# Two-block attention recommender scoring last positions against every item

A Trainium2 kernel in raw Bass, and a series of changes to it. Each change is traced through the code, then its result is given.

The kernel handles `STEPS` steps of `U` = 4 groups; in each step Pool gathers item embeddings into `emb` by indirect DMA, eight gathers per group. Positions are added into `placed_emb`, DVE masks and normalises the result into `seq` and `xn`, and a gain product goes to `xg`, whose row sums give the query mask. PE does transposes and products in eight PSUM banks, which ACT and DVE empty, for one full attention block and a second one kept to the last position. Afterwards the item table is loaded over `emb` in chunks of 1000 columns, split into bf16 parts and multiplied with the final vectors. Raw semaphores order everything, mostly with counts of the form `i * U + u + 1`.

## The inputs

The reference program's inputs, by name, type and shape:

~~~text
r_input_ids: int32 [512, 64]
L0_rec_item_emb: float32 [25001, 64]
L0_rec_pos_emb: float32 [64, 64]
L0_rec_ln1_g: float32 [2, 64]
L0_rec_ln1_b: float32 [2, 64]
L0_rec_Wq: float32 [2, 64, 64]
L0_rec_bq: float32 [2, 64]
L0_rec_Wk: float32 [2, 64, 64]
L0_rec_bk: float32 [2, 64]
L0_rec_Wv: float32 [2, 64, 64]
L0_rec_bv: float32 [2, 64]
L0_rec_ln2_g: float32 [2, 64]
L0_rec_ln2_b: float32 [2, 64]
L0_rec_W1: float32 [2, 64, 64]
L0_rec_b1: float32 [2, 64]
L0_rec_W2: float32 [2, 64, 64]
L0_rec_b2: float32 [2, 64]
L0_rec_lnf_g: float32 [64]
L0_rec_lnf_b: float32 [64]
L0_rec_out_item_emb: float32 [25000, 64]
~~~

## The kernel

This version passes the check below. Parts that the changes do not touch are left out, as marked.

~~~python
from contextlib import ExitStack
import concourse.bass as bass
from concourse import mybir
F32 = mybir.dt.float32
BF16 = mybir.dt.bfloat16
I32 = mybir.dt.int32
ALU = mybir.AluOpType
ACT = mybir.ActivationFunctionType
AX = mybir.AxisListType
P = 128
D = 64
EPS = 0.001
NEG = -2.0 ** 32
KEY_OFF = -2.0 ** 100
U = 4
J = 4
W = J * P
T = 2 * J
RSQRT_MAGIC = float(0x5F3759DF)
(VAR, VAR2, VARL, RSTD, RSTD2, RSTDL, TMP, TMP2, TMPL,
 SUM, DIF, MEAN, NMAX, ESUM, INV, XSUM, QMASK, SQ, KSUM, NST) = range(20)
ROWS = 32
# ... lines 23 to 25 left out
def build(nc, ids_tok, ids_last, item_emb, vecs, weights, pos, bv_row, ln_rows, items_t,
          ident_c, center_c, mean_c, causal_c, diag2_c, sel1_c, sel2_c, out):
    n_tiles = ids_tok.shape[1]
    STEPS = n_tiles // (U * T)
    NITEMS = items_t.shape[1]
    B = out.shape[0]
    NROW = item_emb.shape[0]
    QL = B // 2
    LC = U * J * 2
    with ExitStack() as ctx:
        def sb(name, shape, dt=F32):
            return ctx.enter_context(nc.sbuf_tensor(name, shape, dt))
        def sem(name):
            return ctx.enter_context(nc.semaphore(name))
        banks = [ctx.enter_context(nc.psum_tensor(f"bank{i}", [P, 512], F32)) for i in range(8)]
# ... lines 41 to 43 left out
        def back(stage, u):
            if stage == 0:
                return banks[4 + u]
            return banks[4 + ((stage - 1) * U + u) % 3]
# ... lines 48 to 57 left out
        wmean = sb("wmean", [P, 5])
        pos2 = sb("pos2", [P, D])
        bvr = sb("bvr", [P, D])
        gain_row = sb("gain_row", [P, D])
        bias_row = sb("bias_row", [P, D])
        bv3 = sb("bv3", [P, 3, D], BF16)
# ... lines 64 to 73 left out
        mlast = sb("mlast", [P, QL])
        emb = sb("emb", [P, U, W])
        placed_emb = sb("placed_emb", [P, U, W])
        seq = sb("seq", [P, U, W])
        seqT = sb("seqT", [P, U, W])
        KT = sb("KT", [P, U, W])
        V = sb("V", [P, U, W])
        xn = sb("xn", [P, U, W])
        xT = sb("xT", [P, U, W])
        QT = sb("QT", [P, U, W])
        att = sb("att", [P, U, W])
        PT = sb("PT", [P, U, W])
        zq = sb("zq", [P, U, W])
        xg = sb("xg", [P, U, W])
        sel1f = zq[0:U * T, :, :].rearrange("p u w -> p (u w)")
        sel2f = xg[0:U * T, 0, :]
        x2T = sb("x2T", [P, U, W])
        HT = sb("HT", [P, U, W])
# ... lines 92 to 99 left out
        xl = sb("xl", [P, 8, LC])
        QB = sb("QB", [P, U, ROWS])
        AB = sb("AB", [P, U, ROWS])
        s2 = sb("s2", [P, W])
        s2v = sb("s2v", [P, 4])
        PT2 = sb("PT2", [P, W])
        o2 = sb("o2", [P, P])
        XL = sb("XL", [P, QL])
        OT = sb("OT", [P, QL])
        s_const = sem("s_const")
        s_ids = sem("s_ids")
        s_zero = sem("s_zero")
        s_prep = sem("s_prep")
        s_idx = sem("s_idx")
        s_now = sem("s_now")
        s_gath = [sem(f"s_gath{u}") for u in range(U)]
        s_room = sem("s_room")
        s_raw = sem("s_raw")
        s_raw_dve = sem("s_raw_dve")
        s_xg_dve = sem("s_xg_dve")
        s_seq = sem("s_seq")
        s_stat = sem("s_stat")
        s_rsq = sem("s_rsq")
        s_var = sem("s_var")
        s_dif = sem("s_dif")
        s_sum = sem("s_sum")
        s_m2 = sem("s_m2")
        s_mean = sem("s_mean")
        s_shift = sem("s_shift")
        s_koff = sem("s_koff")
        s_xn = sem("s_xn")
        s_xg = sem("s_xg")
        s_xsum = sem("s_xsum")
        s_qm = sem("s_qm")
        p_seqT = sem("p_seqT")
        s_seqT = sem("s_seqT")
        p_K = sem("p_K")
        s_K = sem("s_K")
# ... lines 138 to 191 left out
        c_PT = sem("c_PT")
        c_pO = sem("c_pO")
        c_O = sem("c_O")
        c_pOT = sem("c_pOT")
        c_OT = sem("c_OT")
        za = seq[:, 0, 0:QL]
        zc = seq[:, 1, 0:QL]
        zs = seq[:, 2, 0:QL]
        zv = seq[:, 3, 0:QL]
        zr = xn[:, 0, 0:QL]
        zn = xn[:, 1, 0:QL]
        zx = xn[:, 2, 0:QL]
        zh = xn[:, 3, 0:QL]
        zy = att[:, 0, 0:QL]
        zt = x2T[:, 0, 0:QL]
        qml = att[:, 1, 0:QL]
        FT = att[:, 2, :]
        FR = att[:, 3, :]
        FM = PT[:, 0, :]
        f_hi = sb("f_hi", [P, B], BF16)
        f_mid = sb("f_mid", [P, B], BF16)
        f_hl = sb("f_hl", [P, B], BF16)
        NB = 500
        NC = 1000
        CH = NITEMS // NC
        NT = B // P
        it32 = [emb[0:D, 2 * i:2 * i + 2, :].rearrange("p a b -> p (a b)")[:, 0:NC] for i in range(2)]
        irem = xg[0:D, 0:2, :].rearrange("p a b -> p (a b)")[:, 0:NC]
        imid = sb("imid", [D, NC], BF16)
        SLOTS = 4
        ix = [sb(f"ix{i}", [P, NC], BF16) for i in range(SLOTS)]
        iy = [sb(f"iy{i}", [P, NC], BF16) for i in range(SLOTS)]
        AHEAD = 3
        FIRST = 2
        ROUNDS = (CH - FIRST - AHEAD) // SLOTS
        assert CH * NC == NITEMS and FIRST + AHEAD + ROUNDS * SLOTS == CH and CH % 2 == 1
        ost = [(KT, V, QT, HT)[i][:, 2 * k:2 * k + 2, :].rearrange("p a b -> p (a b)")[:, 0:NC]
               for k in range(2) for i in range(4)]
# ... lines 230 to 234 left out
        f_split = sem("f_split")
        i_load = [sem(f"i_load{i}") for i in range(2)]
        i_hi = sem("i_hi")
        i_rem = sem("i_rem")
        i_mid = sem("i_mid")
        i_hs = sem("i_hs")
        i_xy = sem("i_xy")
        i_mm = sem("i_mm")
        o_even = sem("o_even")
        o_odd = sem("o_odd")
        o_st = [sem(f"o_st{i}") for i in range(2)]
        block = ctx.enter_context(nc.Block())
        def v1(c, h=None):
            return vec[:, c:c + 1] if h is None else vec[D * h:D * h + D, c:c + 1]
        def tiles(buf, u):
            return buf[:, u, :].rearrange("p (t f) -> p t f", f=D)
        def spread(small):
            return small.unsqueeze(2).broadcast_to([P, T, D])
        gain_b = gain_row[:, :].unsqueeze(1).broadcast_to([P, T, D])
        pos_b = pos2[:, :].unsqueeze(1).broadcast_to([P, T, D])
        DVE_SUMS = 2
        DVE_GAINS = 3
        def summed(eng, i, u):
            if isinstance(i, int) and i < DVE_SUMS:
                eng.wait_ge(s_raw_dve, i * U + u + 1)
            else:
                eng.wait_ge(s_raw, (i - DVE_SUMS) * U + u + 1)
        def multiplied(eng, i, u):
            if isinstance(i, int) and i < DVE_GAINS:
                eng.wait_ge(s_xg_dve, i * U + u + 1)
            else:
                eng.wait_ge(s_xg, (i - DVE_GAINS) * U + u + 1)
        n_const = [0]
        n_prep = [0]
        @block.sync
        def _(sp):
            def load(dst, src):
                sp.dma_start(dst, src).then_inc(s_const, 16)
                n_const[0] += 16
            sp.dma_start(ids_i[:, :], ids_tok).then_inc(s_ids, 16)
            for h in range(2):
                load(idl_i[D * h:D * h + D, :], ids_last[h:h + 1, :].broadcast_to([D, QL]))
            load(ident[:, :], ident_c)
            load(center[:, :], center_c)
            load(mean_m[:, :], mean_c)
            load(causal[:, :], causal_c)
            load(diag2[:, :], diag2_c)
            load(sel1f, sel1_c)
            load(sel2f, sel2_c)
            for h in range(2):
                load(vec[D * h:D * h + D, :], vecs)
                load(pos2[D * h:D * h + D, :], pos)
            load(bvr[:, :], bv_row.broadcast_to([P, D]))
            load(gain_row[:, :], ln_rows[0:1, :].broadcast_to([P, D]))
            load(bias_row[:, :], ln_rows[1:2, :].broadcast_to([P, D]))
            sp.wait_ge(s_zero, 1)
            for h in range(2):
                load(wbd[D * h:D * h + D, :, D * h:D * h + D], weights)
            def store(c, k):
                for t in range(NT):
                    sp.wait_ge(o_even, (c * NT + t) + 1)
                    sp.wait_ge(o_odd, (c * NT + t) + 1)
                    sp.dma_start(out[P * t:P * t + P, bass.ds(c * NC, NC)],
                                 ost[k * NT + t]).then_inc(o_st[k], 16)
            with sp.Fori(0, CH // 2) as c2:
                store(c2 * 2, 0)
                store(c2 * 2 + 1, 1)
            store(CH - 1, 0)
            for k in range(2):
                sp.wait_ge(o_st[k], 16 * NT * ((CH + 1 - k) // 2))
        @block.gpsimd
        def _(pool):
            pool.memset(wbd[:, :, :], 0.0).then_inc(s_zero, 1)
            pool.memset(QB[:, :, :], 0.0).then_inc(s_zero, 1)
            def gather(i, u):
                if u == 0:
                    if not isinstance(i, int) or i > 0:
                        for v in range(U):
                            pool.wait_ge(s_gath[v], i * (16 * T))
                    pool.tensor_copy(idx_now[:, :], idx[:, bass.ds(i * (U * T), U * T)]).then_inc(s_now, 1)
                    pool.wait_ge(s_now, i + 1)
                if not isinstance(i, int) or i > 0:
                    summed(pool, i - 1, u)
                pool.sem_inc(s_room, 1)
                for t in range(T):
                    pool.indirect_dma_start(
                        out=emb[:, u, D * t:D * t + D], out_offset=None, in_=item_emb,
                        in_offset=bass.IndirectOffsetOnAxis(ap=idx_now[:, u * T + t:u * T + t + 1], axis=0),
                    ).then_inc(s_gath[u], 16)
            pool.wait_ge(s_idx, 1)
            pool.wait_ge(s_zero, 2)
            def gained(i):
                for u in range(U):
                    if not isinstance(i, int) or i > 0:
                        pool.wait_ge(s_xsum, (i - 1) * U + u + 1)
                    pool.wait_ge(s_xn, i * U + u + 1)
                    pool.tensor_tensor(tiles(xg, u), tiles(xn, u), gain_b, ALU.mult).then_inc(s_xg, 1)
            def placed(i, u):
                if not isinstance(i, int) or i > 0:
                    pool.wait_ge(s_seq, (i - 1) * U + u + 1)
                pool.wait_ge(s_gath[u], (i + 1) * (16 * T))
                pool.tensor_tensor(tiles(placed_emb, u), tiles(emb, u), pos_b, ALU.add).then_inc(s_raw, 1)
            for i in range(DVE_SUMS):
                for u in range(U):
                    gather(i, u)
            pool.wait_ge(s_const, n_const[0])
            for i in (2, 3, 4):
                for u in range(U):
                    gather(i, u)
                for u in range(U):
                    placed(i, u)
            gained(3)
            with pool.Fori(5, STEPS) as i:
                for u in range(U):
                    gather(i, u)
                for u in range(U):
                    placed(i, u)
                gained(i - 1)
            gained(STEPS - 1)
            def load_items(c, k, first=False):
                if not first:
                    pool.wait_ge(i_hi, c - 1)
                    pool.wait_ge(i_rem, c - 1)
                pool.dma_start(it32[k], items_t[:, bass.ds(c * NC, NC)]).then_inc(i_load[k], 16)
            pool.wait_ge(s_raw, (STEPS - DVE_SUMS) * U)
            load_items(0, 0, True)
            load_items(1, 1, True)
            with pool.Fori(1, CH // 2) as c2:
                load_items(c2 * 2, 0)
                load_items(c2 * 2 + 1, 1)
            load_items(CH - 1, 0)
        @block.vector
        def _(dve):
            step_no = n_prep
            def prep(ins):
                step_no[0] += 1
                ins.then_inc(s_prep, 1)
                dve.wait_ge(s_prep, step_no[0])
            dve.wait_ge(s_ids, 16)
            prep(dve.tensor_copy(ids_f[:, :], ids_i[:, :]))
            prep(dve.tensor_scalar(mask[:, :], ids_f[:, :], float(NROW - 1), None, ALU.not_equal))
            prep(dve.tensor_scalar(ids_n[:, :], ids_f[:, :], 0.0, float(NROW), ALU.is_lt, ALU.mult))
            prep(dve.tensor_tensor(ids_f[:, :], ids_f[:, :], ids_n[:, :], ALU.add))
            prep(dve.tensor_scalar(ids_f[:, :], ids_f[:, :], 0.0, float(NROW - 1), ALU.max, ALU.min))
            dve.tensor_copy(idx[:, :], ids_f[:, :]).then_inc(s_idx, 1)
# ... lines 380 to 385 left out
            for h in range(2):
                a, b = D * h, D * h + D
                blk = wbd[a:b, WV0, a:b]
                prep(dve.tensor_reduce(wmean[a:b, 0:1], blk, AX.X, ALU.add))
                prep(dve.tensor_scalar(wmean[a:b, 1:2], wmean[a:b, 0:1], 1.0 / D, None, ALU.mult))
                prep(dve.tensor_scalar(blk, blk, wmean[a:b, 1:2], None, ALU.subtract))
            prep(dve.tensor_reduce(wmean[:, 4:5], bias_row[:, :], AX.X, ALU.add))
            prep(dve.tensor_reduce(wmean[:, 2:3], bvr[:, :], AX.X, ALU.add))
            prep(dve.tensor_scalar(wmean[:, 3:4], wmean[:, 2:3], 1.0 / D, None, ALU.mult))
            prep(dve.tensor_scalar(bvr[:, :], bvr[:, :], wmean[:, 3:4], None, ALU.subtract))
# ... lines 396 to 400 left out
            rows = bv_rows[:, :].rearrange("p (t f) -> p t f", f=D)
            part = [bv3[:, k, :].unsqueeze(1).broadcast_to([P, T, D]) for k in range(3)]
            prep(dve.tensor_scalar(rows, part[0], ident[:, 0:1], None, ALU.mult))
            for k in (1, 2):
                prep(dve.scalar_tensor_tensor(out=rows, in0=part[k], scalar=ident[:, k:k + 1], in1=rows,
                                              op0=ALU.mult, op1=ALU.add))
            prep(dve.memset(ones3[:, :], 1.0))
            prep(dve.memset(bkrep[:, :], 0.0))
            prep(dve.tensor_scalar(bkrep[:, :], bkrep[:, :], v1(BK1), None, ALU.add))
            causal_b = causal[:, :].unsqueeze(1).broadcast_to([P, T, D])
            RSQRT = 11
            def rsqrt_chain(n, rows):
                k = [0]
                def step(ins):
                    k[0] += 1
                    ins.then_inc(s_rsq, 1)
                    dve.wait_ge(s_rsq, n * RSQRT + k[0])
                def rows_of(first):
                    return st[:, first + rows[0]:first + rows[1], :, :].rearrange("p k u t -> p (k u t)")
                v, y, t = rows_of(VAR), rows_of(RSTD), rows_of(TMP)
                step(dve.tensor_scalar(y.bitcast(I32), v.bitcast(I32), 1, None, ALU.logical_shift_right))
                step(dve.tensor_scalar(y.bitcast(I32), y.bitcast(I32), -1.0, RSQRT_MAGIC, ALU.mult, ALU.add))
                for _ in range(3):
                    step(dve.tensor_tensor(t, v, y, ALU.mult))
                    step(dve.scalar_tensor_tensor(out=t, in0=t, scalar=-0.5, in1=y, op0=ALU.mult, op1=ALU.mult))
                    step(dve.scalar_tensor_tensor(out=y, in0=t, scalar=1.5, in1=y, op0=ALU.add, op1=ALU.mult))
            def uses(i):
                return (0, 2, 3, 5)[i] if isinstance(i, int) and i < 4 else i + 3
            def flat(k):
                return st[:, k, :, :].rearrange("p u t -> p (u t)")
            def pre_seq(i):
                for u in range(U):
                    n = i * U + u
                    m = mask[:, bass.ds(n * T, T)]
                    if not isinstance(i, int) or i > 0:
                        dve.wait_ge(p_seqT, (i - 1) * U + u + 1)
                    if isinstance(i, int) and i < DVE_SUMS:
                        dve.wait_ge(s_gath[u], (i + 1) * (16 * T))
                        dve.tensor_tensor(tiles(placed_emb, u), tiles(emb, u), pos_b, ALU.add).then_inc(s_raw_dve, 1)
                    summed(dve, i, u)
                    dve.tensor_tensor(tiles(seq, u), tiles(placed_emb, u), spread(m), ALU.mult).then_inc(s_seq, 1)
            def pre_bn(i, u):
                dve.wait_ge(s_seq, i * U + u + 1)
                for t in range(T):
                    last = dve.bn_stats(stat[:, u, t, :], seq[:, u, D * t:D * t + D])
                last.then_inc(s_stat, 1)
            def pre_var(i):
                dve.wait_ge(s_stat, i * U + U)
                me, Me = stat[:, :, :, 1], stat[:, :, :, 2]
                mo, Mo = stat[:, :, :, 4], stat[:, :, :, 5]
                dve.tensor_tensor(st[:, DIF, :, :], me, mo, ALU.subtract).then_inc(s_dif, 1)
                dve.tensor_tensor(st[:, SUM, :, :], me, mo, ALU.add).then_inc(s_sum, 1)
                dve.wait_ge(s_dif, 2 * i + 1)
                dve.tensor_tensor(flat(DIF), flat(DIF), flat(DIF), ALU.mult).then_inc(s_dif, 1)
                dve.tensor_tensor(st[:, TMP, :, :], Me, Mo, ALU.add).then_inc(s_m2, 1)
                dve.wait_ge(s_sum, i + 1)
                dve.tensor_scalar(flat(MEAN), flat(SUM), 0.5, None, ALU.mult).then_inc(s_mean, 1)
                dve.wait_ge(s_dif, 2 * i + 2)
                dve.wait_ge(s_m2, 2 * i + 1)
                dve.scalar_tensor_tensor(out=flat(TMP), in0=flat(DIF), scalar=D / 4.0, in1=flat(TMP),
                                         op0=ALU.mult, op1=ALU.add).then_inc(s_m2, 1)
                dve.wait_ge(s_m2, 2 * i + 2)
                dve.tensor_scalar(flat(VAR), flat(TMP), 1.0 / D, EPS, ALU.mult, ALU.add).then_inc(s_var, 1)
                dve.wait_ge(s_var, i + 1)
            def pre_norm(i):
                dve.wait_ge(s_mean, i + 1)
                for u in range(U):
                    n = i * U + u
                    if not isinstance(i, int) or i > 0:
                        dve.wait_ge(p_xT, (i - 1) * U + u + 1)
                        multiplied(dve, i - 1, u)
                    dve.tensor_tensor(tiles(xn, u), tiles(seq, u), spread(st[:, MEAN, u, :]),
                                      ALU.subtract).then_inc(s_shift, 1)
                    dve.wait_ge(s_shift, n + 1)
                    dve.tensor_tensor(tiles(xn, u), tiles(xn, u), spread(st[:, RSTD, u, :]),
                                      ALU.mult).then_inc(s_xn, 1)
                dve.tensor_scalar(koff[:, :], flat(SUM), 0.0, KEY_OFF, ALU.is_equal, ALU.mult).then_inc(s_koff, 1)
            def front_qmask(i):
                for u in range(U):
                    if isinstance(i, int) and i < DVE_GAINS:
                        dve.wait_ge(s_xn, i * U + u + 1)
                        dve.tensor_tensor(tiles(xg, u), tiles(xn, u), gain_b, ALU.mult).then_inc(s_xg_dve, 1)
                    multiplied(dve, i, u)
                    dve.tensor_reduce(st[:, XSUM, u, :], tiles(xg, u), AX.X, ALU.add).then_inc(s_xsum, 1)
                dve.wait_ge(s_xsum, i * U + U)
                nat = st[:, XSUM, :, :].rearrange("p u (j h) -> p (u j) h", h=2)
                scl = st[:, QMASK, :, :].rearrange("p u (j s) -> p (u j) s", s=2)
                for h in range(2):
                    for s in range(2):
                        last = dve.tensor_scalar(scl[D * h:D * h + D, :, s], nat[D * s:D * s + D, :, h],
                                                 wmean[D * s:D * s + D, 4:5], 0.0, ALU.add, ALU.not_equal)
                last.then_inc(s_qm, 1)
            def front_scores(i, u):
                n = i * U + u
                dve.wait_ge(p_S, n + 1)
                if not isinstance(i, int) or i > 0:
                    dve.wait_ge(p_PT, (i - 1) * U + u + 1)
                sc = front[u][:, :].rearrange("p (t k) -> p t k", k=D)
                dve.scalar_tensor_tensor(out=tiles(att, u), in0=sc, scalar=NEG, in1=causal_b,
                                         op0=ALU.max, op1=ALU.min).then_inc(s_S, 1)
                dve.wait_ge(s_S, n + 1)
                dve.tensor_reduce(st[:, NMAX, u, :], tiles(att, u), AX.X, ALU.max,
                                  negate=True).then_inc(s_max, 1)
            def front_norm(i, u):
# ... lines 505 to 511 left out
                dve.wait_ge(s_inv, n + 1)
                dve.tensor_tensor(tiles(att, u), tiles(att, u), spread(st[:, INV, u, :]),
                                  ALU.mult).then_inc(s_P, 1)
            def back_square_sum(i, u):
                dve.wait_ge(s_sq, i * U + u + 1)
                dve.tensor_reduce(st[:, SQ, u, :], tiles(zq, u), AX.X, ALU.add).then_inc(s_ss, 1)
            def back_var(i):
                dve.wait_ge(s_ss, i * U + U)
                dve.tensor_scalar(flat(VAR2), flat(SQ), 1.0 / D, EPS, ALU.mult, ALU.add).then_inc(s_var2, 1)
                dve.wait_ge(s_var2, i + 1)
            def back_norm(i):
                for u in range(U):
                    z = back(0, u)[:, :].rearrange("p (t f) -> p t f", f=D)
                    dve.tensor_tensor(tiles(zq, u), z, spread(st[:, RSTD2, u, :]), ALU.mult).then_inc(s_zn, 1)
            def back_out(i, u):
                if not isinstance(i, int) or i > 0:
                    dve.wait_ge(c_pS, i)
                dve.wait_ge(p_Y, i * U + u + 1)
                dve.scalar_tensor_tensor(out=seq2T[:, u, :], in0=back(3, u)[:, :], scalar=v1(B20),
                                         in1=x2T[:, u, :], op0=ALU.add, op1=ALU.add).then_inc(s_seq2T, 1)
            def last_columns(i):
                dve.wait_ge(s_seq2T, i * U + U)
                cols = seq2T[:, :, :].rearrange("p u (c q) -> p u c q", q=D)[:, :, :, D - 1]
                dve.tensor_tensor(xl[:, 0, :].rearrange("p (u c) -> p u c", u=U), cols,
                                  mlast[:, bass.ds(i * LC, LC)].rearrange("p (u c) -> p u c", u=U),
                                  ALU.mult).then_inc(c_last, 1)
            def back_tokens(i, groups):
                for u in groups:
                    n = i * U + u
                    if not isinstance(i, int) or i > 0:
                        dve.wait_ge(c_pO, i)
                    dve.wait_ge(p_seq2, n + 1)
                    m = mask[:, bass.ds(n * T, T)]
                    dve.tensor_tensor(tiles(seq2, u), back(4, u)[:, :].rearrange("p (t f) -> p t f", f=D),
                                      spread(m), ALU.mult).then_inc(s_seq2, 1)
            def back_key_mask(i):
                for u in range(U):
                    dve.wait_ge(s_seq2, i * U + u + 1)
                    last = dve.tensor_reduce(st[:, KSUM, u, :], tiles(seq2, u), AX.X, ALU.add)
                last.then_inc(s_ksum2, 1)
                dve.wait_ge(s_ksum2, i + 1)
                dve.tensor_scalar(koff2[:, :], flat(KSUM), 0.0, KEY_OFF,
                                  ALU.is_equal, ALU.mult).then_inc(s_koff2, 1)
            def last_centre(i):
                dve.wait_ge(c_pc, i + 1)
                dve.tensor_copy(xl[:, 1, :], spare[:, 0:LC]).then_inc(c_cen, 1)
                dve.wait_ge(c_cen, i + 1)
                dve.tensor_tensor(xl[:, 2, :], xl[:, 1, :], xl[:, 1, :], ALU.mult).then_inc(c_sq, 1)
            def last_var(i):
                dve.wait_ge(c_pv, i + 1)
                dve.tensor_scalar(flat(VARL), spare[:, 0:LC], EPS, None, ALU.add).then_inc(c_var, 1)
                dve.wait_ge(c_var, i + 1)
            def last_norm(i):
                dve.tensor_tensor(xl[:, 5, :], xl[:, 1, :], flat(RSTDL), ALU.mult).then_inc(c_xn, 1)
            def last_scores(i):
                dve.wait_ge(c_pS, i + 1)
                dve.scalar_tensor_tensor(out=s2[:, :], in0=spare[:, :], scalar=NEG, in1=diag2[:, :],
                                         op0=ALU.max, op1=ALU.min).then_inc(c_S, 1)
                dve.wait_ge(c_S, i + 1)
                dve.tensor_reduce(s2v[:, 0:1], s2[:, :], AX.X, ALU.max, negate=True).then_inc(c_max, 1)
            def last_probs(i):
                dve.wait_ge(c_exp, i + 1)
                dve.reciprocal(s2v[:, 2:3], s2v[:, 1:2]).then_inc(c_inv, 1)
                dve.wait_ge(c_inv, i + 1)
                dve.tensor_scalar(s2[:, :], s2[:, :], s2v[:, 2:3], None, ALU.mult).then_inc(c_P, 1)
            def last_attended(i):
                dve.wait_ge(c_pO, i + 1)
                dve.tensor_copy(o2[:, :], spare[:, 0:P]).then_inc(c_O, 1)
# ... lines 580 to 587 left out
            def pre(i):
                pre_seq(i)
                for u in range(U):
                    pre_bn(i, u)
                pre_var(i)
                rsqrt_chain((0, 1, None, 4, 6)[i], (0, 1))
                pre_norm(i)
            def split(c, slot):
                dve.wait_ge(i_hi, c + 1)
                if not isinstance(c, int) or c > 0:
                    dve.wait_ge(i_xy, c)
                dve.tensor_tensor(irem, it32[0 if slot % 2 == 0 else 1], ix[slot][0:D, :],
                                  ALU.subtract).then_inc(i_rem, 1)
                dve.wait_ge(i_rem, c + 1)
# ... lines 602 to 605 left out
            EARLY, MIDDLE, LATE, ROWS_LATE = 1, 2, 3, 4
            def body(i, when, a, b, c):
                p = when == EARLY
                own = isinstance(i, int) and i == 2
                if c:
                    back_key_mask(i - 2)
# ... lines 612 to 627 left out
                if p or b or c:
                    rsqrt_chain(uses(i), (0 if p or own else 1 if b else 2, 3 if c else 2 if b else 1))
                if c:
                    last_norm(i - 2)
                if c and not b:
                    split(0, 0)
                    split(1, 1)
# ... lines 635 to 646 left out
                for u in range(U):
                    if a:
                        front_scores(i, u)
                    if u == 0 and c:
                        last_probs(i - 2)
                    if b:
                        back_out(i - 1, u)
                    if u >= 2 and a:
                        front_norm(i, u - 2)
                if b:
# ... lines 657 to 681 left out
            body(3, MIDDLE, True, True, True)
            with dve.Fori(4, STEPS - 1) as i:
                body(i, EARLY, True, True, True)
            body(STEPS - 1, False, True, True, True)
            body(STEPS, False, False, True, True)
            def drain_even(c, k, free=None):
                if free is not None:
                    dve.wait_ge(o_st[k], free)
                for t in range(NT):
                    dve.wait_ge(i_mm, c * NT * 2 + 2 * t + 1)
                    dve.tensor_copy(ost[k * NT + t][:, 0:NB], banks[2 * t][:, 0:NB]).then_inc(o_even, 1)
            body(STEPS + 1, False, False, False, True)
            def own(ins, k=[0]):
                k[0] += 1
                ins.then_inc(e_dve, 1)
                dve.wait_ge(e_dve, k[0])
            def rsqrt():
                own(dve.reciprocal(zr, zr))
                own(dve.tensor_tensor(zt, zv, zr, ALU.mult))
                own(dve.tensor_tensor(zt, zt, zr, ALU.mult))
                own(dve.tensor_scalar(zt, zt, -0.5, 1.5, ALU.mult, ALU.add))
                own(dve.tensor_tensor(zr, zr, zt, ALU.mult))
            dve.wait_ge(c_OT, STEPS)
            dve.drain().then_inc(e_go, 1)
            dve.wait_ge(e_pe, 2)
            own(dve.tensor_scalar(qml, hi[1][:, 0:QL], 0.0, None, ALU.not_equal))
            own(dve.scalar_tensor_tensor(out=za, in0=hi[0][:, 0:QL], scalar=v1(BV1), in1=qml,
                                         op0=ALU.add, op1=ALU.mult))
            own(dve.tensor_tensor(za, za, XL[:, :], ALU.add))
            dve.wait_ge(e_pe, 3)
            own(dve.tensor_copy(zc, lo[0][:, 0:QL]))
            dve.wait_ge(e_pe, 4)
            dve.tensor_scalar(zv, lo[1][:, 0:QL], EPS, None, ALU.add).then_inc(e_var, 1)
            dve.wait_ge(e_act, 2)
            rsqrt()
# ... lines 717 to 719 left out
            own(dve.scalar_tensor_tensor(out=zy, in0=lo[3][:, 0:QL], scalar=v1(B21), in1=zx,
                                         op0=ALU.add, op1=ALU.add))
            own(dve.tensor_tensor(zy, zy, mlast[:, :], ALU.mult))
            dve.wait_ge(e_pe, 7)
            own(dve.tensor_copy(zc, hi[2][:, 0:QL]))
            dve.wait_ge(e_pe, 8)
            dve.tensor_scalar(zv, hi[3][:, 0:QL], EPS, None, ALU.add).then_inc(e_var, 1)
            dve.wait_ge(e_act, 6)
            rsqrt()
# ... lines 729 to 741 left out
            for c in range(FIRST):
                split(c + AHEAD, (c + AHEAD) % SLOTS)
                drain_even(c, c)
            with dve.Fori(0, ROUNDS) as rd:
                for q in range(SLOTS):
                    c = rd * SLOTS + (FIRST + q)
# ... lines 748 to 752 left out
        def _(act):
            def front_copy(i, out, p_sem, s_sem, func=ACT.Copy, **kw):
                for u in range(U):
                    act.wait_ge(p_sem, i * U + u + 1)
                    act.activation(out[:, u, :], front[u][:, :], func, **kw).then_inc(s_sem, 1)
            def front_values(i):
                for u in range(U):
                    if not isinstance(i, int) or i > 0:
                        act.wait_ge(p_z, (i - 1) * U + u + 1)
                    act.wait_ge(p_V, i * U + u + 1)
                    act.activation(V[:, u, :], front[u][:, :], ACT.Copy).then_inc(s_V, 1)
            def front_koffT(i):
                act.wait_ge(p_koff, i + 1)
                act.activation(koffT[:, :], front[0][0:U * T, 0:P], ACT.Copy).then_inc(s_koffT, 1)
# ... lines 767 to 774 left out
            def back_copy(i, k, out, p_sem, s_sem, func, groups=range(U), **kw):
                for u in groups:
                    act.wait_ge(p_sem, i * U + u + 1)
                    act.activation(out[:, u, :], back(k, u)[:, :], func, **kw).then_inc(s_sem, 1)
            def last_keys(i):
                act.wait_ge(c_pk, i + 1)
                act.activation(koffT2[:, :], spare[0:U * T, 0:P], ACT.Copy).then_inc(c_kT, 1)
            def last_affine(i):
                act.wait_ge(c_xn, i + 1)
                act.activation(xl[:, 7, :], xl[:, 5, :], ACT.Identity, bias=v1(LN1B1),
                               scale=v1(LN1G1)).then_inc(c_x, 1)
            def last_keep(i):
                act.activation(XL[:, bass.ds(i * LC, LC)], xl[:, 5, :], ACT.Identity, bias=v1(LN1B1),
                               scale=v1(LN1G1)).then_inc(c_XL, 1)
# ... lines 789 to 796 left out
            def last_weighted(i):
                act.wait_ge(c_pa, i + 1)
                act.activation(AB[:, :, :].rearrange("p u c -> p (u c)"), spare[:, 0:P],
                               ACT.Copy).then_inc(c_AB, 1)
            def last_exp(i):
                act.wait_ge(c_max, i + 1)
                act.activation(s2[:, :], s2[:, :], ACT.Exp, bias=s2v[:, 0:1],
                               accum_out=s2v[:, 1:2]).then_inc(c_exp, 1)
            def last_turned(i):
                act.wait_ge(c_pPT, i + 1)
                act.activation(PT2[:, :], spare[:, :], ACT.Copy).then_inc(c_PT, 1)
            def body(i, a, b, c):
# ... lines 809 to 839 left out
                if a:
                    front_exp(i, (2, 3))
                    front_copy(i, PT, p_PT, s_PT)
            body(0, True, False, False)
            body(1, True, True, False)
            with act.Fori(2, STEPS) as i:
                body(i, True, True, True)
            body(STEPS, False, True, True)
            def high(c, slot, loads):
                act.wait_ge(i_load[slot % 2], loads * 16)
                if not isinstance(c, int) or c >= SLOTS:
                    act.wait_ge(i_mm, (c - (SLOTS - 1)) * (2 * NT))
                act.activation(ix[slot][0:D, :], it32[slot % 2], ACT.Copy).then_inc(i_hi, 1)
                act.wait_ge(i_hi, c + 1)
                act.activation(iy[slot][D:P, :], ix[slot][0:D, :], ACT.Copy).then_inc(i_hs, 1)
            def drain_odd(c, k, free=None):
                if free is not None:
                    act.wait_ge(o_st[k], free)
                for t in range(NT):
                    act.wait_ge(i_mm, c * NT * 2 + 2 * t + 2)
                    act.activation(ost[k * NT + t][:, NB:NC], banks[2 * t + 1][:, 0:NB],
                                   ACT.Copy).then_inc(o_odd, 1)
            high(0, 0, 1)
            high(1, 1, 1)
            body(STEPS + 1, False, False, True)
            act.wait_ge(e_dve, 4)
            act.activation(zs, lo[0][:, 0:QL], ACT.Square).then_inc(e_act, 1)
# ... lines 867 to 878 left out
            for c in range(2, FIRST + AHEAD):
                high(c, c % SLOTS, c // 2 + 1)
                if c >= AHEAD:
                    drain_odd(c - AHEAD, c - AHEAD)
            with act.Fori(0, ROUNDS) as rd:
                for q in range(SLOTS):
                    c = rd * SLOTS + (FIRST + q)
# ... lines 886 to 890 left out
        def _(pe):
            def mm(o, l, r, start=True):
                return pe.matmul(o, l, r, start=start, stop=True, skip_group_check=True)
            def turn(bank, src):
                for j in range(J):
                    last = pe.transpose(bank[:, P * j:P * j + P], src[:, P * j:P * j + P], ident[:, :])
                return last
            pe.wait_ge(s_prep, n_prep[0])
            pe.wait_ge(s_const, n_const[0])
            def front_seqT(i):
                for u in range(U):
                    n = i * U + u
                    if not isinstance(i, int) or i > 0:
                        pe.wait_ge(s_PT, (i - 1) * U + u + 1)
                    pe.wait_ge(s_seq, n + 1)
                    turn(front[u], seq[:, u, :]).then_inc(p_seqT, 1)
            def front_keys(i):
                for u in range(U):
                    pe.wait_ge(s_seqT, i * U + u + 1)
                    mm(front[u][:, :], wbd[:, WK0, :], seqT[:, u, :]).then_inc(p_K, 1)
# ... lines 911 to 917 left out
            def front_koffT(i):
                pe.wait_ge(s_V, i * U + 1)
                pe.wait_ge(s_koff, i + 1)
                pe.transpose(front[0][0:U * T, 0:P], koff[:, :], ident[:, :]).then_inc(p_koff, 1)
            def front_xT(i, groups):
                pe.wait_ge(s_koffT, i + 1)
                for u in groups:
                    n = i * U + u
                    pe.wait_ge(s_V, n + 1)
                    pe.wait_ge(s_xn, n + 1)
                    turn(front[u], xn[:, u, :]).then_inc(p_xT, 1)
            def front_query(i):
                for u in range(U):
                    pe.wait_ge(s_xT, i * U + u + 1)
                    mm(front[u][:, :], wbd[:, WQ0, :], xT[:, u, :]).then_inc(p_Q, 1)
# ... lines 933 to 943 left out
            def front_turn(i, groups):
                for u in groups:
                    pe.wait_ge(s_P, i * U + u + 1)
                    turn(front[u], att[:, u, :]).then_inc(p_PT, 1)
            def back_room(i, u, before, same):
                if u < U - 1:
                    pe.wait_ge(before, i * U + u + 2)
                else:
                    pe.wait_ge(same, i * U + 1)
            def back_hidden(i):
                for u in range(U):
                    back_room(i, u, s_x2T, s_H)
                    pe.wait_ge(s_x2T, i * U + u + 1)
                    mm(back(2, u)[:, :], wbd[:, W10, :], x2T[:, u, :]).then_inc(p_H, 1)
            def back_out(i, u):
                back_room(i, u, s_H, s_seq2T)
                pe.wait_ge(s_H, i * U + u + 1)
                mm(back(3, u)[:, :], wbd[:, W20, :], HT[:, u, :]).then_inc(p_Y, 1)
            def last_weighted(i):
                pe.wait_ge(c_QB, i + 1)
                mm(spare[:, 0:P], wbd[:, WKT1, :], QB[:, :, :].rearrange("p u c -> p (u c)")).then_inc(c_pa, 1)
# ... lines 965 to 972 left out
            def last_turn(i):
                pe.wait_ge(c_P, i + 1)
                turn(spare, s2[:, :]).then_inc(c_pPT, 1)
# ... lines 976 to 983 left out
            def last_back(i):
                pe.wait_ge(c_O, i + 1)
                pe.transpose(spare[:, 0:P], o2[:, :], ident[:, :]).then_inc(c_pOT, 1)
# ... lines 987 to 1002 left out
            def back_x2T(i, groups):
                for u in groups:
                    if u == U - 1:
                        pe.wait_ge(s_x2T, i * U + 1)
                    pe.wait_ge(s_zn, i * U + u + 1)
                    turn(back(1, u), zq[:, u, :]).then_inc(p_x2T, 1)
            def back_tokens(i, groups):
                for u in groups:
                    back_room(i, u, s_seq2T, s_seq2)
                    pe.wait_ge(s_seq2T, i * U + u + 1)
                    turn(back(4, u), seq2T[:, u, :]).then_inc(p_seq2, 1)
            def last_centre(i):
                if not isinstance(i, int) or i > 0:
                    pe.wait_ge(c_OT, i)
                pe.wait_ge(c_last, i + 1)
                mm(spare[:, 0:LC], center[:, :], xl[:, 0, :]).then_inc(c_pc, 1)
            def last_var(i):
                pe.wait_ge(c_sq, i + 1)
                mm(spare[:, 0:LC], mean_m[:, :], xl[:, 2, :]).then_inc(c_pv, 1)
            def last_query(i, b):
                if b:
                    pe.wait_ge(s_zn, (i + 2) * U)
                pe.wait_ge(c_x, i + 1)
                mm(spare[:, 0:LC], wbd[:, WQ1, :], xl[:, 7, :]).then_inc(c_pq, 1)
            def last_keys(i):
                pe.wait_ge(c_AB, i + 1)
                pe.wait_ge(s_koff2, i + 1)
                pe.transpose(spare[0:U * T, 0:P], koff2[:, :], ident[:, :]).then_inc(c_pk, 1)
# ... lines 1031 to 1090 left out
            body(STEPS + 1, False, False, True)
            pe.wait_ge(c_OT, STEPS)
            mm(hi[0][:, 0:QL], wbd[:, WV1, :], OT[:, :]).then_inc(e_pe, 1)
            mm(hi[1][:, 0:QL], mean_m[:, :], XL[:, :]).then_inc(e_pe, 1)
# ... lines 1095 to 1107 left out
            def product(c, slot):
                pe.wait_ge(i_xy, c + 1)
                pe.wait_ge(i_hs, c + 1)
                for t in range(NT):
                    for half in range(2):
                        b = banks[2 * t + half]
                        if not isinstance(c, int) or c > 0:
                            pe.wait_ge(o_even if half == 0 else o_odd, (c - 1) * NT + t + 1)
                        xs = ix[slot][:, NB * half:NB * half + NB]
                        ys = iy[slot][:, NB * half:NB * half + NB]
# ... lines 1118 to 1125 left out
def kernel(r_input_ids, L0_rec_item_emb, L0_rec_pos_emb, L0_rec_ln1_g, L0_rec_ln1_b, L0_rec_Wq, L0_rec_bq,
# ... lines 1127 to 1181 left out
    args = [nc.dram_tensor(k, v.shape, mybir.dt.from_np(v.dtype), kind="ExternalInput").ap()
            for k, v in arrays.items()]
    out = nc.dram_tensor("scores_out", (nb, L0_rec_out_item_emb.shape[0]), F32, kind="ExternalOutput").ap()
# ... lines 1185 to 1188 left out
~~~

## The check

Each version is built for the chip and then run in the instruction-level simulator with its race detector on. The run must end, and the outputs must be finite and agree with the reference within bounds. A version can fail by a data race (a PSUM bank conflict among them), a semaphore race, a deadlock, NaN or inf, wrong values, a read of memory that it has not written, or a refusal by the build. The simulator fills memory that was never written with NaN and refuses most reads of bytes that still belong to an earlier tile.

## Change 1, to the kernel above

~~~diff
--- before.py
+++ after.py
@@ -115,8 +115,6 @@
         s_gath = [sem(f"s_gath{u}") for u in range(U)]
         s_room = sem("s_room")
         s_raw = sem("s_raw")
-        s_raw_dve = sem("s_raw_dve")
-        s_xg_dve = sem("s_xg_dve")
         s_seq = sem("s_seq")
         s_stat = sem("s_stat")
         s_rsq = sem("s_rsq")
@@ -252,18 +250,7 @@
             return small.unsqueeze(2).broadcast_to([P, T, D])
         gain_b = gain_row[:, :].unsqueeze(1).broadcast_to([P, T, D])
         pos_b = pos2[:, :].unsqueeze(1).broadcast_to([P, T, D])
-        DVE_SUMS = 2
-        DVE_GAINS = 3
-        def summed(eng, i, u):
-            if isinstance(i, int) and i < DVE_SUMS:
-                eng.wait_ge(s_raw_dve, i * U + u + 1)
-            else:
-                eng.wait_ge(s_raw, (i - DVE_SUMS) * U + u + 1)
-        def multiplied(eng, i, u):
-            if isinstance(i, int) and i < DVE_GAINS:
-                eng.wait_ge(s_xg_dve, i * U + u + 1)
-            else:
-                eng.wait_ge(s_xg, (i - DVE_GAINS) * U + u + 1)
+        DVE_STEPS = 2
         n_const = [0]
         n_prep = [0]
         @block.sync
@@ -314,7 +301,7 @@
                     pool.tensor_copy(idx_now[:, :], idx[:, bass.ds(i * (U * T), U * T)]).then_inc(s_now, 1)
                     pool.wait_ge(s_now, i + 1)
                 if not isinstance(i, int) or i > 0:
-                    summed(pool, i - 1, u)
+                    pool.wait_ge(s_raw, (i - 1) * U + u + 1)
                 pool.sem_inc(s_room, 1)
                 for t in range(T):
                     pool.indirect_dma_start(
@@ -334,15 +321,26 @@
                     pool.wait_ge(s_seq, (i - 1) * U + u + 1)
                 pool.wait_ge(s_gath[u], (i + 1) * (16 * T))
                 pool.tensor_tensor(tiles(placed_emb, u), tiles(emb, u), pos_b, ALU.add).then_inc(s_raw, 1)
-            for i in range(DVE_SUMS):
+            for i in range(DVE_STEPS):
                 for u in range(U):
                     gather(i, u)
             pool.wait_ge(s_const, n_const[0])
-            for i in (2, 3, 4):
-                for u in range(U):
-                    gather(i, u)
-                for u in range(U):
-                    placed(i, u)
+            for u in range(U):
+                gather(2, u)
+                if u:
+                    placed(2, u - 1)
+            placed(2, U - 1)
+            for u in range(U):
+                gather(3, u)
+            for u in range(U):
+                placed(3, u)
+            gather(4, 0)
+            gather(4, 1)
+            gained(2)
+            gather(4, 2)
+            gather(4, 3)
+            for u in range(U):
+                placed(4, u)
             gained(3)
             with pool.Fori(5, STEPS) as i:
                 for u in range(U):
@@ -356,7 +354,7 @@
                     pool.wait_ge(i_hi, c - 1)
                     pool.wait_ge(i_rem, c - 1)
                 pool.dma_start(it32[k], items_t[:, bass.ds(c * NC, NC)]).then_inc(i_load[k], 16)
-            pool.wait_ge(s_raw, (STEPS - DVE_SUMS) * U)
+            pool.wait_ge(s_raw, STEPS * U)
             load_items(0, 0, True)
             load_items(1, 1, True)
             with pool.Fori(1, CH // 2) as c2:
@@ -434,10 +432,10 @@
                     m = mask[:, bass.ds(n * T, T)]
                     if not isinstance(i, int) or i > 0:
                         dve.wait_ge(p_seqT, (i - 1) * U + u + 1)
-                    if isinstance(i, int) and i < DVE_SUMS:
+                    if isinstance(i, int) and i < DVE_STEPS:
                         dve.wait_ge(s_gath[u], (i + 1) * (16 * T))
-                        dve.tensor_tensor(tiles(placed_emb, u), tiles(emb, u), pos_b, ALU.add).then_inc(s_raw_dve, 1)
-                    summed(dve, i, u)
+                        dve.tensor_tensor(tiles(placed_emb, u), tiles(emb, u), pos_b, ALU.add).then_inc(s_raw, 1)
+                    dve.wait_ge(s_raw, n + 1)
                     dve.tensor_tensor(tiles(seq, u), tiles(placed_emb, u), spread(m), ALU.mult).then_inc(s_seq, 1)
             def pre_bn(i, u):
                 dve.wait_ge(s_seq, i * U + u + 1)
@@ -468,7 +466,7 @@
                     n = i * U + u
                     if not isinstance(i, int) or i > 0:
                         dve.wait_ge(p_xT, (i - 1) * U + u + 1)
-                        multiplied(dve, i - 1, u)
+                        dve.wait_ge(s_xg, (i - 1) * U + u + 1)
                     dve.tensor_tensor(tiles(xn, u), tiles(seq, u), spread(st[:, MEAN, u, :]),
                                       ALU.subtract).then_inc(s_shift, 1)
                     dve.wait_ge(s_shift, n + 1)
@@ -477,10 +475,10 @@
                 dve.tensor_scalar(koff[:, :], flat(SUM), 0.0, KEY_OFF, ALU.is_equal, ALU.mult).then_inc(s_koff, 1)
             def front_qmask(i):
                 for u in range(U):
-                    if isinstance(i, int) and i < DVE_GAINS:
+                    if isinstance(i, int) and i < DVE_STEPS:
                         dve.wait_ge(s_xn, i * U + u + 1)
-                        dve.tensor_tensor(tiles(xg, u), tiles(xn, u), gain_b, ALU.mult).then_inc(s_xg_dve, 1)
-                    multiplied(dve, i, u)
+                        dve.tensor_tensor(tiles(xg, u), tiles(xn, u), gain_b, ALU.mult).then_inc(s_xg, 1)
+                    dve.wait_ge(s_xg, i * U + u + 1)
                     dve.tensor_reduce(st[:, XSUM, u, :], tiles(xg, u), AX.X, ALU.add).then_inc(s_xsum, 1)
                 dve.wait_ge(s_xsum, i * U + U)
                 nat = st[:, XSUM, :, :].rearrange("p u (j h) -> p (u j) h", h=2)
~~~

DVE keeps the sums and gain products of the first two steps, both engines now count on `s_raw` and `s_xg`, and Pool's early gathers, sums and products are reordered. Two things are to be checked: whether each `s_raw` count awaited in `pre_seq` and `gather` implies that its own group's sum is complete, and whether the `s_xg` increments of `front_qmask(1)` all precede those of `gained(2)`.

DVE's sums of steps 0 and 1 supply eight increments of `s_raw`, and `placed(2, 0)` on Pool supplies another. Pool's order is `gather(2, 0)`, `gather(2, 1)`, `placed(2, 0)`, `gather(2, 2)`. Ahead of that sum Pool awaits `s_raw` at 5 and 6, `s_seq` at 5 and `s_gath[0]` at 384, so six DVE sums are certain. `pre_seq(1)` at u = 2 issues the seventh, then waits for `s_raw` >= 7. Six plus Pool's one is also 7.

The wait can therefore pass with DVE's own sum in flight, and the mask product reads an unfinished `placed_emb[:, 2, :]`; the Trainium skill's VectorE page says queue order does not protect such a read. `gather(2, 2)` awaits the same 7 behind `placed(2, 0)`, so it too can refill `emb[:, 2, :]` before DVE's step-1 sum has read it.

`gained(2)` needs `s_xn` at 9, made in `pre_norm(2)` after `s_xg` >= 5. That fifth increment comes from `front_qmask(1)`, whose last wait on `s_xg`, for 8, precedes `pre_norm(2)` on DVE's queue. This place holds; the `s_raw` counts race.

Verdict: it fails with a semaphore race.

Result: the version failed with a semaphore race.

~~~text
SemaphoreRace: Pool (I-452) increments semaphore 111:s_raw from 8 to 9 and is not ordered after DVE (I-1252)'s wait for it >= 7, which can be met by DVE (I-1250) (incremented it to 7) and also by this update: on hardware the wait may pass after either.
~~~

## Change 2, to the kernel above

~~~diff
--- before.py
+++ after.py
@@ -250,20 +250,6 @@
             return buf[:, u, :].rearrange("p (t f) -> p t f", f=D)
         def spread(small):
             return small.unsqueeze(2).broadcast_to([P, T, D])
-        gain_b = gain_row[:, :].unsqueeze(1).broadcast_to([P, T, D])
-        pos_b = pos2[:, :].unsqueeze(1).broadcast_to([P, T, D])
-        DVE_SUMS = 2
-        DVE_GAINS = 3
-        def summed(eng, i, u):
-            if isinstance(i, int) and i < DVE_SUMS:
-                eng.wait_ge(s_raw_dve, i * U + u + 1)
-            else:
-                eng.wait_ge(s_raw, (i - DVE_SUMS) * U + u + 1)
-        def multiplied(eng, i, u):
-            if isinstance(i, int) and i < DVE_GAINS:
-                eng.wait_ge(s_xg_dve, i * U + u + 1)
-            else:
-                eng.wait_ge(s_xg, (i - DVE_GAINS) * U + u + 1)
         n_const = [0]
         n_prep = [0]
         @block.sync
@@ -314,7 +300,7 @@
                     pool.tensor_copy(idx_now[:, :], idx[:, bass.ds(i * (U * T), U * T)]).then_inc(s_now, 1)
                     pool.wait_ge(s_now, i + 1)
                 if not isinstance(i, int) or i > 0:
-                    summed(pool, i - 1, u)
+                    pool.wait_ge(s_raw, (i - 1) * U + u + 1)
                 pool.sem_inc(s_room, 1)
                 for t in range(T):
                     pool.indirect_dma_start(
@@ -323,28 +309,50 @@
                     ).then_inc(s_gath[u], 16)
             pool.wait_ge(s_idx, 1)
             pool.wait_ge(s_zero, 2)
+            gain_b = gain_row[:, :].unsqueeze(1).broadcast_to([P, T, D])
             def gained(i):
                 for u in range(U):
                     if not isinstance(i, int) or i > 0:
                         pool.wait_ge(s_xsum, (i - 1) * U + u + 1)
                     pool.wait_ge(s_xn, i * U + u + 1)
                     pool.tensor_tensor(tiles(xg, u), tiles(xn, u), gain_b, ALU.mult).then_inc(s_xg, 1)
+            pos_b = pos2[:, :].unsqueeze(1).broadcast_to([P, T, D])
             def placed(i, u):
                 if not isinstance(i, int) or i > 0:
                     pool.wait_ge(s_seq, (i - 1) * U + u + 1)
                 pool.wait_ge(s_gath[u], (i + 1) * (16 * T))
                 pool.tensor_tensor(tiles(placed_emb, u), tiles(emb, u), pos_b, ALU.add).then_inc(s_raw, 1)
-            for i in range(DVE_SUMS):
-                for u in range(U):
-                    gather(i, u)
+            gather(0, 0)
+            gather(0, 1)
             pool.wait_ge(s_const, n_const[0])
-            for i in (2, 3, 4):
-                for u in range(U):
-                    gather(i, u)
-                for u in range(U):
-                    placed(i, u)
-            gained(3)
-            with pool.Fori(5, STEPS) as i:
+            placed(0, 0)
+            gather(0, 2)
+            placed(0, 1)
+            gather(0, 3)
+            placed(0, 2)
+            placed(0, 3)
+            gather(1, 0)
+            gather(1, 1)
+            gained(0)
+            gather(1, 2)
+            gather(1, 3)
+            for u in range(U):
+                placed(1, u)
+            gather(2, 0)
+            gather(2, 1)
+            placed(2, 0)
+            gained(1)
+            gather(2, 2)
+            placed(2, 1)
+            gather(2, 3)
+            placed(2, 2)
+            placed(2, 3)
+            for u in range(U):
+                gather(3, u)
+            for u in range(U):
+                placed(3, u)
+            gained(2)
+            with pool.Fori(4, STEPS) as i:
                 for u in range(U):
                     gather(i, u)
                 for u in range(U):
@@ -356,7 +364,7 @@
                     pool.wait_ge(i_hi, c - 1)
                     pool.wait_ge(i_rem, c - 1)
                 pool.dma_start(it32[k], items_t[:, bass.ds(c * NC, NC)]).then_inc(i_load[k], 16)
-            pool.wait_ge(s_raw, (STEPS - DVE_SUMS) * U)
+            pool.wait_ge(s_raw, STEPS * U)
             load_items(0, 0, True)
             load_items(1, 1, True)
             with pool.Fori(1, CH // 2) as c2:
@@ -434,10 +442,7 @@
                     m = mask[:, bass.ds(n * T, T)]
                     if not isinstance(i, int) or i > 0:
                         dve.wait_ge(p_seqT, (i - 1) * U + u + 1)
-                    if isinstance(i, int) and i < DVE_SUMS:
-                        dve.wait_ge(s_gath[u], (i + 1) * (16 * T))
-                        dve.tensor_tensor(tiles(placed_emb, u), tiles(emb, u), pos_b, ALU.add).then_inc(s_raw_dve, 1)
-                    summed(dve, i, u)
+                    dve.wait_ge(s_raw, n + 1)
                     dve.tensor_tensor(tiles(seq, u), tiles(placed_emb, u), spread(m), ALU.mult).then_inc(s_seq, 1)
             def pre_bn(i, u):
                 dve.wait_ge(s_seq, i * U + u + 1)
@@ -468,7 +473,7 @@
                     n = i * U + u
                     if not isinstance(i, int) or i > 0:
                         dve.wait_ge(p_xT, (i - 1) * U + u + 1)
-                        multiplied(dve, i - 1, u)
+                        dve.wait_ge(s_xg, (i - 1) * U + u + 1)
                     dve.tensor_tensor(tiles(xn, u), tiles(seq, u), spread(st[:, MEAN, u, :]),
                                       ALU.subtract).then_inc(s_shift, 1)
                     dve.wait_ge(s_shift, n + 1)
@@ -477,10 +482,7 @@
                 dve.tensor_scalar(koff[:, :], flat(SUM), 0.0, KEY_OFF, ALU.is_equal, ALU.mult).then_inc(s_koff, 1)
             def front_qmask(i):
                 for u in range(U):
-                    if isinstance(i, int) and i < DVE_GAINS:
-                        dve.wait_ge(s_xn, i * U + u + 1)
-                        dve.tensor_tensor(tiles(xg, u), tiles(xn, u), gain_b, ALU.mult).then_inc(s_xg_dve, 1)
-                    multiplied(dve, i, u)
+                    dve.wait_ge(s_xg, i * U + u + 1)
                     dve.tensor_reduce(st[:, XSUM, u, :], tiles(xg, u), AX.X, ALU.add).then_inc(s_xsum, 1)
                 dve.wait_ge(s_xsum, i * U + U)
                 nat = st[:, XSUM, :, :].rearrange("p u (j h) -> p (u j) h", h=2)
~~~

All position sums and gain products move to Pool, counted on `s_raw` and `s_xg` alone, with Pool's first four steps written out and its loop starting at 4. Two things are to be checked: whether the `s_xn` and `s_xsum` waits in `gained(0)` and `gained(1)` depend only on earlier Pool work, and whether `gained(0)` writes `xg` only after the last read of `sel2f`.

`gained(0)` awaits `s_xn` at 1 to 4. DVE reaches those in `pre_norm(0)`, which skips its `p_xT` and `s_xg` waits, from `seq` groups needing `s_raw` 1 to 4; `placed(0, 0)` to `placed(0, 3)` stand ahead. `gained(1)` awaits `s_xsum` at 1 to 4, which `front_qmask(0)` gives after `s_xg` 1 to 4 of `gained(0)`. It also awaits `s_xn` at 5 to 8: `pre_seq(1)` needs `s_raw` 5 to 8 from `placed(1, u)`, and `pre_norm(1)` needs `s_xg` 1 to 4 and `p_xT` 1 to 4, whose `front_xT(0)` names step-0 counts. On DVE's queue `front_qmask(0)` and `pre_norm(1)` come before `pre_seq(2)`: in the kernel above `pre_norm(1)` awaits the `s_xg_dve` counts that `front_qmask(0)` makes on the same queue, and it reads the `seq` that `pre_seq(2)` overwrites. All that Pool work precedes `gained(1)`, so no circle forms.

`sel2f` is `xg[0:U * T, 0, :]`, loaded under `s_const`, which Pool awaits in full before `placed(0, 0)`. Its reader is in the lines left out, and has to come before the kernel's own step-0 product, which overwrites `tiles(xg, 0)` too, behind the same `s_xn` count; so it belongs to the preparation. Each `prep` awaits its completion on `s_prep`, and `pre_norm` is defined below those calls. DVE's first `s_xn` increment follows the preparation, and so does Pool's write.

Verdict: it passes the check.

Result: the version passed the check.

## Change 3, on top of change 2

~~~diff
--- before.py
+++ after.py
@@ -115,8 +115,6 @@
         s_gath = [sem(f"s_gath{u}") for u in range(U)]
         s_room = sem("s_room")
         s_raw = sem("s_raw")
-        s_raw_dve = sem("s_raw_dve")
-        s_xg_dve = sem("s_xg_dve")
         s_seq = sem("s_seq")
         s_stat = sem("s_stat")
         s_rsq = sem("s_rsq")
@@ -351,8 +349,15 @@
                 gather(3, u)
             for u in range(U):
                 placed(3, u)
+            gather(4, 0)
+            gather(4, 1)
             gained(2)
-            with pool.Fori(4, STEPS) as i:
+            gather(4, 2)
+            gather(4, 3)
+            for u in range(U):
+                placed(4, u)
+            gained(3)
+            with pool.Fori(5, STEPS) as i:
                 for u in range(U):
                     gather(i, u)
                 for u in range(U):
~~~

Step 4 is peeled from Pool's loop, with `gained(2)` placed between its gathers and `gained(3)` after its sums, and two semaphore declarations are dropped. Two things are to be checked: whether everything DVE needs to satisfy the waits in `gained(2)` is issued by Pool ahead of it, and whether the peeled code and `Fori(5, STEPS)` perform each `gather`, `placed` and `gained` exactly once in order.

`gained(2)` awaits `s_xsum` at 5 to 8 and `s_xn` at 9 to 12. The `s_xsum` counts come from `front_qmask(1)`, which needs `s_xg` 5 to 8, made by `gained(1)`. The `s_xn` counts come from `pre_norm(2)`, which needs the same `s_xg` counts and `seq` groups built from `s_raw` 9 to 12, made by `placed(2, u)`. Both calls stand earlier on Pool's queue. The two gathers now in front await `s_gath[v]` at 4 * 128 = 512 from `gather(3, u)`, and `s_raw` at 13 and 14 from `placed(3, 0)` and `placed(3, 1)`, also earlier. Nothing DVE needs for `gained(2)` lies behind it.

`gather` and `placed` run for 0 to 4 in the peeled code and for 5 to `STEPS - 1` in `pool.Fori(5, STEPS)`. `gained` runs for 0 to 3 peeled, for 4 to `STEPS - 2` as `gained(i - 1)`, then as `gained(STEPS - 1)`. Each runs once, in rising order, so the n-th increment of `s_raw` and `s_xg` still belongs to group n - 1. Each wait keeps naming its own group.

Verdict: it passes the check.

Result: the version passed the check.

## Change 4, to the kernel above

~~~diff
--- before.py
+++ after.py
@@ -356,7 +356,7 @@
                     pool.wait_ge(i_hi, c - 1)
                     pool.wait_ge(i_rem, c - 1)
                 pool.dma_start(it32[k], items_t[:, bass.ds(c * NC, NC)]).then_inc(i_load[k], 16)
-            pool.wait_ge(s_raw, (STEPS - DVE_SUMS) * U)
+            pool.wait_ge(s_raw, STEPS * U)
             load_items(0, 0, True)
             load_items(1, 1, True)
             with pool.Fori(1, CH // 2) as c2:
~~~

The wait on `s_raw` before Pool's first `load_items` now asks for `STEPS * U` in place of `(STEPS - DVE_SUMS) * U`. Two things are to be checked: whether the increments that `placed` makes to `s_raw` add up to the awaited count, and whether passing the wait means that the last sum has read `emb` before `it32` is loaded over it.

`placed` is called for steps 2, 3 and 4 ahead of Pool's loop and for 5 to `STEPS - 1` inside `pool.Fori(5, STEPS)`, with one increment for each of four groups. That makes `(STEPS - 2) * 4`, or `STEPS * U - 8`. The eight sums of steps 0 and 1 run on DVE in `pre_seq` and increment `s_raw_dve`. The awaited `STEPS * U` is eight more than `s_raw` ever reaches.

`it32[0]` and `it32[1]` lie over `emb[0:D, 0:2, :]` and `emb[0:D, 2:4, :]`, of which each `placed` reads its own group before its increment. A count of `STEPS * U - 8` already means that `placed(STEPS - 1, 3)` and all others are complete, so passing a larger count would protect `emb` as well. The wait is simply never passed.

All producers of `s_raw` are spent when Pool parks there, so `load_items(0, 0, True)` is not issued and `i_load[0]` stays 0. ACT in `high(0, 0, 1)` awaits 16 of it, so `i_hi` stays 0. DVE in `split(0, 0)` awaits `i_hi` >= 1. Every engine is left waiting, and the run cannot end.

Verdict: it deadlocks.

Result: the version deadlocked.

~~~text
DeadlockException: Deadlock detected!
simulate(): machine quiescent with 29 timeline(s) still parked — deadlock:
  core 0 I-2784: parked on SemWait { wait: SyncWait { sync_type: semaphore, id: 199, ant_name: Some("i_hi"), wait_mode: sem_ge_imm, wait_value: Some(1), wait_reg: None }, receive_overhead_ns: 7 }
  core 0 I-2786: parked on DeviceAcquire { device: Engine { engine: DVE, component: WAIT_STAGE }, role: OTHER, parts: DeviceParts { mask: 65535, mode: 0 } }
  core 0 I-2788: parked on DeviceAcquire { device: Engine { engine: DVE, component: WAIT_STAGE }, role: OTHER, parts: DeviceParts { mask: 65535, mode: 0 } }
  core 0 I-2789: parked on DeviceAcquire { device: Engine { engine: DVE, component: WAIT_STAGE }, role: OTHER, parts: DeviceParts { mask: 65535, mode: 0 } }
[cut]
~~~
